# A change to a kernel

A Trainium2 kernel in raw Bass. Each change is traced through the code before it is run; then its result is given, and at the end why.

## The inputs

From the reference program:

~~~python
kernel_name = 'mk_seq_postln_d4_jaxref_r8_6464d3'
~~~

The reference program's inputs, by name, type and shape:

~~~text
L0_attn_x: float32 [1, 1024, 256]
L0_attn_w_project: float32 [768, 256]
L0_attn_w_out: float32 [256, 256]
L0_ffn_w_gate: int8 [256, 1024]
L0_ffn_w_up: int8 [256, 1024]
L0_ffn_w_down: int8 [1024, 256]
L0_ffn_s_gate: float32 [1024]
L0_ffn_s_up: float32 [1024]
L0_ffn_s_down: float32 [256]
L1_attn_Wq: float32 [256, 256]
L1_attn_Wk: float32 [256, 64]
L1_attn_Wv: float32 [256, 64]
L1_attn_Wo: float32 [256, 256]
L1_attn_lam: float32 [16]
L1_ffn_gate_weight: float32 [8, 256]
L1_ffn_gate_w: float32 [8, 176, 256]
L1_ffn_up_w: float32 [8, 176, 256]
L1_ffn_down_w: float32 [8, 256, 176]
L1_ffn_sh_gate_w: float32 [352, 256]
L1_ffn_sh_up_w: float32 [352, 256]
L1_ffn_sh_down_w: float32 [256, 352]
L2_attn_w_qkv: float32 [256, 768]
L2_attn_w_out: float32 [256, 256]
L2_ffn_weight: float32 [256, 256]
L2_ffn_bias: float32 [256]
L3_attn_Wq: float32 [256, 256]
L3_attn_Wk: float32 [256, 256]
L3_attn_Wv: float32 [256, 256]
L3_attn_Wo: float32 [256, 256]
L3_ffn_W_up: float32 [1024, 256]
L3_ffn_W_gate: float32 [1024, 256]
L3_ffn_W_down: float32 [256, 1024]
~~~

## The kernel

This version passes the check below. Parts that the changes do not touch are left out, as marked.

~~~python
from contextlib import ExitStack
import numpy as np
import concourse.bass as bass
from concourse import mybir
F32 = mybir.dt.float32
BF16 = mybir.dt.bfloat16
F32R = mybir.dt.float32r
I32 = mybir.dt.int32
I8 = mybir.dt.int8
ALU = mybir.AluOpType
ACT = mybir.ActivationFunctionType
AX = mybir.AxisListType
# ... lines 13 to 15 left out
S = 1024
D = 256
NT = S // P
ND = D // P
HALF = 512
TH = HALF // P
NH, HD = 16, 16
HG = 4
NG = NH // HG
STRIP = 32
ROWS = 64
DUP = ROWS // HD
TWO = P // ROWS
# ... lines 29 to 37 left out
KV = 4
WIN = 64
EW = 5
UW = 8
EXPERTS, F_EXP, F_SH = 8, 176, 352
F_MOE = EXPERTS * F_EXP + F_SH
# ... lines 44 to 62 left out
    for at, n in ((C_LOW8, 8), (C_LOW4, 4)):
# ... lines 64 to 93 left out
ATT, WATT, GLU, MOE, BIN, TERN = range(6)
SUBLAYERS = (ATT, GLU, WATT, MOE, ATT, BIN, ATT, TERN)
# ... lines 96 to 106 left out
OUT_FIRST = {ATT: 1, GLU: 1, WATT: 0, MOE: 0, BIN: 1, TERN: 1}
def halves_out(s):
    first = OUT_FIRST[SUBLAYERS[s]]
# ... lines 110 to 112 left out
STAGES = [(0, 0), (0, 1), (1, 1), (2, 1), (3, 1), (3, 0), (2, 0), (1, 0)]
# ... lines 114 to 119 left out
def operands(first, second):
    def build(kind, side, g, half):
        return kind, side, g, half
    early = [build("b", side, 0, first) for side in "qk"] + [build("s", side, 0, first) for side in "qk"] \
        + [build("s", "q", 1, first), ("x1",)] + [build("b", side, 0, second) for side in "qk"] \
        + [build("s", side, 0, second) for side in "qk"] + [build("s", "k", 1, first)]
    late = [("v", k) for k in range(TH)] + [build("s", side, 1, second) for side in "qk"]
    for pair in ((0, 1), (1, 1)):
# ... lines 128 to 147 left out
def attention_plan(s):
    clock, plan, done, bases = Clock(), [], {}, []
    first, second = halves_in(s)
# ... lines 151 to 163 left out
    def issue(item):
# ... lines 165 to 185 left out
        elif kind == "pv":
            clock.tensor(start, 2 * clock.SWITCH + 1.675 * columns(item))
            done[item] = clock.pe
            if item[3] == TH * (item[2] + 1) - 1:
                acc = ("acc",) + item[1:3]
# ... lines 191 to 229 left out
    def ready(item):
# ... lines 231 to 258 left out
        if kind == "proj":
            return max(done[("outT",)], clock.r[0])
        if kind == "new":
            return done["norm"]
        if kind == "x1":
            return max(6500, clock.e[0])
        if kind == "b":
# ... lines 266 to 269 left out
            return max(clock.e[0], done.get(("x1",), 0) if item[3] == second else 0)
        if kind == "s":
            return max(clock.e[0], done[("b", item[1], item[2] // 2, item[3])])
        if kind == "v":
            return max(clock.e[0], done[("x1",)])
        if kind == "suffix":
            return None if ("v", TH - 1) not in done else max(clock.r[0], done[("v", TH - 1)])
    while build or units or exps or pvs or turns or accs or out:
# ... lines 278 to 280 left out
        for rank, queue in ((-9000, turns), (-200, pvs), (-500, accs), (-400, out), (-300, extra), (None, exps),
                            (None, units), (800, build)):
            if queue:
                at = ready(queue[0])
                if at is not None:
                    if rank is None:
                        rank = (clock.act if queue is exps else clock.dve - LEAN) - max(clock.pe, at)
                    found.append([at, rank, queue])
        if build and found[-1][2] is build:
            need = [x for x in wanted(units[0]) if x[0] == "s"] if units else []
            late = [("v", pvs[0][3] // 2)] if all(("exp",) + pvs[0][1:] + (i,) in done for i in range(TWO)) else []
            if any(x not in done for x in need + late):
# ... lines 293 to 296 left out
    if s == 4:
        at = plan.index(("accT",) + STAGES[-3])
        plan[at:at] = [("weights", n) for n in range(6)]
    return plan
W_SOON, W_LATE = halves_in(SUBLAYERS.index(WATT))
W_OUT, W_END = halves_out(SUBLAYERS.index(WATT))
assert (W_SOON, W_LATE) == (W_END, W_OUT) == (1, 0)
# ... lines 304 to 339 stand in the diff
            plan.append(("proj", step[6]))
        if k >= 3:
            plan.append(("uT", k - 3))
        if 3 in step:
            plan.append(("accT", step[3]))
        if 4 in step:
            plan.append(("outT", step[4]))
    last = NT - 1
    tail = [("pv", last), ("proj", last - 1), ("acc", last), ("norm", 0, 0), ("norm", 0, 1), ("accT", last), ("outT", last),
            ("norm", 0, 2), ("proj", last), ("new",), ("norm", 1, 0), ("norm", 1, 1), ("norm", 1, 2)]
    assert all(plan.count((kind, n)) == 1 for kind, top in (("pv", 7), ("acc", 7), ("accT", 7), ("outT", 7), ("proj", 6))
               for n in range(top))
    return early, before, plan + tail
PLANS = {s: attention_plan(s) for s, kind in enumerate(SUBLAYERS) if kind == ATT}
W_EARLY, W_BEFORE, W_PLAN = windowed_plan()
# ... lines 355 to 360 stand in the diff
R_ATT = sum({"max": 2, "accT": 1, "proj": 1}.get(item[0], 0) for item in PLANS[0]) + TH
E_OF = {"b": 1, "v": 1, "s": 1, "mT": 1, "exp": 1, "x1": ND, "outT": ND, "new": ND}
BASES = {s: [item for item in plan if item[0] == "b"] for s, plan in PLANS.items()}
DIAGS = [(g, qh, kb, i) for g, qh in STAGES for kb in range(qh * TH, (qh + 1) * TH) for i in range(2)]
E_BY = {s: {item: sum(E_OF.get(x[0], 0) for x in plan[:n + 1]) for n, item in enumerate(plan)}
        for s, plan in PLANS.items()}
def e_after(s, item):
    plan = PLANS[s]
    return e_before(s) + E_BY[s][item] - (0 if s else ND * (plan.index(item) >= plan.index(("x1",))))
R_GLU = 2 * NF + NT
# ... lines 371 to 377 stand in the diff
    with ExitStack() as ctx:
        def sb(name, shape, dt=F32):
            return ctx.enter_context(nc.sbuf_tensor(name, shape, dt))
        def sem(name):
            return ctx.enter_context(nc.semaphore(name))
        with nc.sbuf_tensor("QO", [P, NH * S], BF16) as QO, \
                nc.sbuf_tensor("KO", [P, NH * S], BF16) as KO, \
                nc.sbuf_tensor("PB", [P, 2 * HG * HALF], F32) as PB, \
                nc.sbuf_tensor("parts", [P, 2, 3, S], BF16) as parts, \
                nc.sbuf_tensor("WF", [P, 2 * ND * F_MOE], F32) as WF:
            pass
        QO_r, KO_r = sb("QO_r", [P, NH * S // 2], F32R), sb("KO_r", [P, NH * S // 2], F32R)
        PB_r = sb("PB_r", [P, 2 * HG * HALF], F32R)
        parts_r = sb("parts_r", [P, 3 * S], F32R)
        WF_r = sb("WF_r", [P, 2 * ND * F_MOE], F32R)
        X = sb("X", [P, NT, D])
        xT = sb("xT", [P, ND, S])
# ... lines 395 to 397 left out
        acc = sb("acc", [P, 2, HALF])
# ... lines 399 to 406 left out
        sel_r = sb("sel_r", [P, 3 * TWO, P], F32R)
# ... lines 408 to 426 left out
        qd, kd = (t[:, :].rearrange("p (g n) -> p g n", g=NH // TWO) for t in (QO_r, KO_r))
        base = parts_r[:, :].rearrange("p (r k n) -> p r k n", r=RING, k=2)
        tri = cst[:, C_MASK:C_MASK + HALF]
        kw_op = KO[:, 0:KV * (WIN + S)].rearrange("p (h n) -> p h n", h=KV)
        q_two = QO[:, :].rearrange("p (g i x n) -> p g x i n", g=NG, i=TWO, x=TWO)
        k_two = KO[:, 0:KV * (WIN + S)].rearrange("p (i x n) -> p x i n", i=TWO, x=TWO)
        sel_w = junk[:, :, :].rearrange("p b n -> p (b n)").rearrange("p (s k x c) -> p s k x c", s=2, k=3, x=TWO)
# ... lines 434 to 436 left out
        pb = PB[:, :].rearrange("p (b h n) -> p b h n", b=2, h=HG)
        sg = PB[:, 0:4 * HALF].rearrange("p (b n) -> p b n", b=4)
        sgu = PB[:, 4 * HALF:7 * HALF].rearrange("p (b n) -> p b n", b=3)
        raw = PB[:, :].bitcast(I8)
        selF = A[0:3 * NEXP1, :, :].rearrange("p t n -> p (t n)")[:, 0:NF_MOE * P]
        selb = acc[0:3 * NEXP1, :, :].rearrange("p b n -> p (b n)").bitcast(BF16)[:, 0:NF_MOE * P]
        tt = cst[:, C_WMASK:C_WMASK + HALF]
        big = rest[:, 0, 0:D]
        carry = rest[:, 1, 0:D]
        rank = PB[:, 6 * HALF:8 * HALF].rearrange("p (b n) -> p b n", b=2)
        pf = parts[:, :, :, :].rearrange("p b k n -> p (b k n)").bitcast(F32)
# ... lines 448 to 454 stand in the diff
        v_back = V[:, NT * KV:2 * NT * KV, :].rearrange("p (t h) c -> p t h c", t=NT)
        gu = WF[:, 0:2 * ND * F].rearrange("p (c k f) -> p c k f", c=ND, k=2)
        wd = WF[:, 2 * ND * F:2 * ND * F + NF * D].rearrange("p (f n) -> p f n", f=NF)
        gu_r = WF_r[:, 0:2 * ND * F].rearrange("p (c k f) -> p c k f", c=ND, k=2)
        wd_r = WF_r[:, 2 * ND * F:2 * ND * F + NF * D].rearrange("p (f n) -> p f n", f=NF)
        hid_k = [t[:, :].rearrange("p (k f n) -> p k f n", k=2, f=NF) for t in (QO_r, KO_r)]
        x_k = [[t.rearrange("p (k c n) -> p k c n", k=2, c=ND) for t in (a, b)]
               for a, b in ((pf[:, 0:2 * S], parts_r[:, 0:2 * S]), (PB[:, 2 * S:4 * S], PB_r[:, 2 * S:4 * S]))]
        gu_moe = WF[:, :].rearrange("p (c k f) -> p c k f", c=ND, k=2)
# ... lines 464 to 472 left out
        pair = [ctx.enter_context(nc.psum_tensor(f"pair{i}", [P, 2, HALF], F32)) for i in range(2)]
        pvb = ctx.enter_context(nc.psum_tensor("pvb", [P, HALF], F32))
        r_full, r_free = sem("r_full"), sem("r_free")
# ... lines 476 to 483 left out
        ld_watt, ld_rope, ld_moe, ld_moed = sem("ld_watt"), sem("ld_rope"), sem("ld_moe"), sem("ld_moed")
# ... lines 485 to 492 left out
        pv_done = sem("pv_done")
        acc_ready = sem("acc_ready")
        em_ready = sem("em_ready")
        xn_ready = sem("xn_ready")
        wm_ready = sem("wm_ready")
        logit_max = sem("logit_max")
        logit_exp = sem("logit_exp")
# ... lines 500 to 505 stand in the diff
        v_there, v_moved = sem("v_there"), sem("v_moved")
        ratio_ready = sem("ratio_ready")
        bin_ready = sem("bin_ready")
        abs_ready = sem("abs_ready")
        tern_scale = sem("tern_scale")
# ... lines 511 to 518 left out
        ACC0 = {0: 0, 2: 8, 4: 16, 6: 24}
        PV0 = {0: 0, 2: 48, 4: 56, 6: 104}
        block = ctx.enter_context(nc.Block())
        @block.sync
        def _(sp):
            def load(dst, src, s):
                sp.dma_start(dst, src).then_inc(s, 16)
            load(xT[:, :, 0:HALF], t_in["xT"][:, :, 0:HALF], ld_x)
            load(WA[0][:, :], t_in["w_att0"], ld_x)
            load(y_f[:, :, :].rearrange("p b n -> p (b n)")[:, 0:3 * TWO * P], t_in["pick"], ld_pick)
            load(xT[:, :, HALF:S], t_in["xT"][:, :, HALF:S], ld_x1)
            load(cst[:, :], t_in["cst"], ld_cst)
            load(X[:, :, :], t_in["x"], ld_res)
            load(raw[:, 0:ND * 2 * F].bitcast(I32), t_in["glu_gu"], ld_glu)
            load(raw[:, ND * 2 * F:ND * 2 * F + NF * D].bitcast(I32), t_in["glu_d"], ld_glu)
            load(sdown[:, :], t_in["glu_sd"].partition_broadcast(P), ld_glu)
            load(WA[1][:, 0:ND * 960], t_in["w_watt"], ld_watt)
            load(WB[:, :, :], t_in["bin_w"], ld_bin)
            load(biasB[:, :], t_in["bin_b"].partition_broadcast(P), ld_bin)
            for s in range(len(SUBLAYERS)):
                if s == 1:
                    sp.wait_ge(xn_ready, NT)
                    load(rope, t_in["rope"], ld_rope)
                    load(junk[:, :, :].rearrange("p b n -> p (b n)").bitcast(I32), t_in["sel_w"], ld_rope)
                if s == 3:
                    sp.wait_ge(xn_ready, 3 * NT)
                    load(selF[:, :], t_in["sel"], ld_sel)
                    load(wd_moe, t_in["moe_d"], ld_moed)
                    load(WA[1][:, :], t_in["w_att3"], ld_att3)
                if s == 4:
                    sp.wait_ge(mp_ready, len(STAGES) + 2)
# ... lines 550 to 556 stand in the diff
                    v_from, v_to = (v.rearrange("p t h c -> p (t h c)") for v in (v_own, v_back))
# ... lines 558 to 563 stand in the diff
                sp.dma_start(x_out[:, sl, :], X[:, sl, :]).then_inc(stored, 16)
            sp.wait_ge(stored, 32)
        ternary_pieces = [(k, gu[:, c, k, lo:lo + HALF], gu_r[:, c, k, lo:lo + HALF])
                          for k in range(2) for c in range(ND) for lo in (0, HALF)] \
            + [(2, WF[:, lo:lo + HALF], WF_r[:, lo:lo + HALF])
               for lo in range(2 * ND * F, 2 * ND * F + NF * D, HALF)]
        @block.gpsimd
        def _(pool):
# ... lines 572 to 581 left out
            def last_bits(s):
                for i in range(2 * NF):
                    n = 2 * NF * int(s > 1) + i
                    pool.wait_ge(h_first, n + 1)
                    pool.tensor_tensor(hid_k[i // NF][:, 1, i % NF, :], rest[:, i % 2, :], acc[:, i % 2, :], ALU.subtract)\
                        .then_inc(h_last, 1)
            def causal_half(s, item):
                _, g, qh, kb, i = item
# ... lines 590 to 597 left out
            def ternary():
                for k, w, w_r in ternary_pieces:
                    step(pool.tensor_scalar(tt[:, :], w, tern[:, 6 + k:7 + k], 1.0, ALU.is_gt, ALU.mult))
                    yield
                    step(pool.tensor_scalar(w, w, tern[:, 9 + k:10 + k], 1.0, ALU.is_lt, ALU.mult))
# ... lines 603 to 639 left out
            pool.memset(kw_op[:, :, 0:WIN], 0.0).then_inc(k_ones, 1)
            pool.wait_ge(k_ones, 1)
            pool.memset(v_back[0:WIN, 0, :, :], 0.0).then_inc(w_blank, 1)
# ... lines 643 to 670 left out
        def _(act):
# ... lines 672 to 677 left out
            def copy_transposed(half):
                for c in range(ND):
                    ps = e_slot()
                    act.activation(xT[:, c, half * HALF:(half + 1) * HALF], ps[:, 0, :], ACT.Copy).then_inc(e_free, 1)
            def cast_constants():
                act.wait_ge(ld_cst, 16)
                act.activation(idb[:, :], idf, ACT.Copy).then_inc(cast_ready, 1)
                act.activation(wmaskb[:, :, :], cst[:, C_WMASK:C_WMASK + 2 * P].rearrange("p (k n) -> p k n", k=2), ACT.Copy)\
                    .then_inc(cast_ready, 1)
            def attention(s):
                scale = 1.0 / 32 if s == LAST_ATT else 0.25
                a = a_of(s)
                n_acc = ACC0[s]
# ... lines 691 to 697 left out
                for item in PLANS[s]:
# ... lines 699 to 703 left out
                    if item[0] == "b":
# ... lines 705 to 707 left out
                        act.activation(y_f[:, n_base % 2, :], ps, ACT.Copy)
                        act.activation(base[:, n_base % RING, 0, :], ps, ACT.Copy).then_inc(e_free, 1)
                        n_base += 1
                    if item[0] == "s":
                        _, side, g, half = item
                        to = qd if side == "q" else kd
                        act.activation(to[:, TWO * g:TWO * g + TWO, half * HALF:(half + 1) * HALF], e_slot()[:, :, :],
                                       ACT.Copy).then_inc(e_free, 1)
                    if item[0] == "mT":
                        _, g, qh = item
                        n = len(STAGES) * a + STAGES.index((g, qh))
                        if s == LAST_ATT:
                            ts = slice(qh * TH, (qh + 1) * TH)
                            act.wait_ge(mp_ready, n + 1)
                            act.activation(em[:, n % 4, ts, :], nm[:, n % 2, ts, :], ACT.Exp, scale=scale)\
                                .then_inc(em_ready, 1)
                        act.activation(ms[:, n % 2, :], e_slot()[:, 0, :], ACT.Copy).then_inc(e_free, 1)
                    if item[0] == "exp":
                        _, g, qh, kb, i = item
# ... lines 727 to 730 left out
                        if st >= 2 and i == 0:
                            act.wait_ge(pv_done, PV0[s] + st - 1)
# ... lines 733 to 735 left out
                    if item[0] == "acc":
                        _, g, qh = item
                        act.wait_ge(pv_done, PV0[s] + STEP[g, qh, TH * (qh + 1) - 1] + 1)
                        act.activation(acc[:, n_acc % 2, :], pvb[:, :], ACT.Copy).then_inc(acc_ready, 1)
                        n_acc += 1
                    if item[0] == "v":
                        _, k = item
                        act.wait_ge(v_blank, {0: 2, 4: 3, 6: 3}[s])
                        act.activation(v_all[:, 2 * k:2 * k + 2, :, 0:HD],
                                       e_slot()[:, 0, :].rearrange("p (t h d) -> p t h d", t=2, d=HD), ACT.Copy)\
                            .then_inc(e_free, 1)
                    if item[0] in ("outT", "new"):
                        copy_transposed(halves_out(s)[0])
                copy_transposed(halves_out(s)[1])
            def highest(i):
                rows = P if W_HALVES[i][0] < 2 else KV * HD
# ... lines 752 to 758 stand in the diff
                        return q_two[:, g, x, :, half * HALF:(half + 1) * HALF]
                    return k_two[:, x, :, WIN + half * HALF:WIN + (half + 1) * HALF]
                for item in W_BEFORE:
                    if item[0] == "R" and item[2]:
# ... lines 763 to 773 stand in the diff
                            act.wait_ge(r_full, uses_of_r(k - EW))
                        for z in range(2):
                            act.wait_ge(wmax_ready, 2 * k + z + 1)
                            for hh in range(HG):
                                last = act.activation(ew[k % EW][:, z, hh, :], slot[:, z, hh * P:(hh + 1) * P], ACT.Exp,
# ... lines 779 to 788 stand in the diff
                def typed(i):
                    act.wait_ge(h_first, n_hid + i + 1)
                    act.activation(hid_k[i // nf][:, 0, i % nf, :], acc[:, i % 2, :], ACT.Copy).then_inc(h_typed, 1)
                for i in range(2 * nf):
                    fc = i % nf
# ... lines 794 to 797 left out
                    if i == LEAD - 1:
                        copy_transposed(halves_in(s)[1])
                        if SUBLAYERS[s] == MOE:
# ... lines 801 to 803 left out
                            act.activation(selb[:, :], selF[:, :], ACT.Copy).then_inc(cast_ready, 1)
# ... lines 805 to 832 left out
        def _(dve):
            r_used = 0
            steps = 0
            def r_slot():
                nonlocal r_used
                r_used += 1
                dve.wait_ge(r_full, r_used)
                return bank[(r_used - 1) % 3]
            def r_done(ins):
                ins.then_inc(r_free, 1)
# ... lines 843 to 874 left out
            def normalise(s, k, which=(0, 1, 2)):
# ... lines 876 to 891 left out
                if 2 in which:
                    for t in range(t0, t0 + TH):
                        dve.tensor_scalar(X[:, t, :], X[:, t, :], mv[:, t, 0:1], lnv[:, 1, t - t0:t - t0 + 1],
                                          ALU.subtract, ALU.mult).then_inc(xn_ready, 1)
                    dve.wait_ge(xn_ready, NT * s + TH * (k + 1))
            def prepare_weights(n):
# ... lines 898 to 904 left out
                if n == 1:
# ... lines 906 to 908 left out
                    dve.tensor_tensor(WB[:, :, :], WB[:, :, :], carry[:, :].unsqueeze(1).to_broadcast([P, ND, D]),
                                      ALU.mult).then_inc(bin_ready, 1)
# ... lines 911 to 917 left out
                if n == 5:
# ... lines 919 to 924 left out
                    dve.tensor_tensor(tern[:, 13:14], tern[:, 4:5], tern[:, 5:6], ALU.mult).then_inc(tern_scale, 1)
# ... lines 926 to 929 left out
            def maximum(b, t, c, j):
                n = min((t + 1) * P - c * HALF, HALF)
                ps = r_slot()
                to = pmx[:, b, c, t, j:j + 1]
# ... lines 934 to 938 left out
            def attention(s):
# ... lines 940 to 944 left out
                for item in PLANS[s]:
# ... lines 946 to 957 left out
                    if item[0] == "max":
                        _, g, t, c, i = item
# ... lines 960 to 963 left out
                    if item[0] == "m":
                        _, g, qh = item
                        n = STAGES.index((g, qh))
                        b = n % 2
                        ts = slice(qh * TH, (qh + 1) * TH)
# ... lines 969 to 981 left out
                    if item[0] == "accT":
                        _, g, qh = item
                        t0 = qh * TH
                        if s == LAST_ATT:
                            dve.wait_ge(em_ready, STAGES.index((g, qh)) + 1)
# ... lines 987 to 992 left out
                        if s != LAST_ATT:
                            step(dve.reciprocal(inv, ps[:, :, :, HD]))
                            r_done(dve.tensor_tensor(o, ps[:, :, :, 0:HD], wide, ALU.mult))
                        else:
                            e = em[:, STAGES.index((g, qh)) % 4, t0:t0 + TH, :]
# ... lines 998 to 1001 left out
                            step(dve.tensor_tensor(den, e, cnt, ALU.mult))
                            step(dve.tensor_tensor(den, ps[:, :, :, HD], den, ALU.add))
                            step(dve.reciprocal(inv, den))
                            step(dve.tensor_tensor(num, w, e.unsqueeze(3).to_broadcast([P, TH, HG, HD]), ALU.mult))
                            step(dve.tensor_tensor(num, ps[:, :, :, 0:HD], num, ALU.add))
                            r_done(dve.tensor_tensor(o, num, wide, ALU.mult))
                    if item[0] == "proj":
# ... lines 1009 to 1015 left out
            def rotate(i, k):
                tile, half = W_HALVES[i]
                rows, sc = (P, SUB ** -0.5) if tile < 2 else (KV * HD, 1.0)
                x = w_buf[i % 2]
                if i == 1 and k == 0:
                    dve.wait_ge(h_last, 2 * NF)
                if i >= 2 and k == (tile == 2):
                    dve.wait_ge(w_lo, i - 1)
                cols = slice(half * HALF, (half + 1) * HALF)
                if tile < 2:
                    r_done(dve.scalar_tensor_tensor(x[0:rows, k, :], r_slot()[0:rows, :], sc,
                                                    rope[0:rows, k, cols], ALU.mult, ALU.mult))
                else:
                    ps = r_slot()
                    step(dve.tensor_tensor(x[0:rows, 0, :], ps[0:rows, :], rope[0:rows, 0, cols], ALU.mult))
                    r_done(dve.tensor_tensor(x[0:rows, 1, :], ps[rows:P, :], rope[rows:P, 1, cols], ALU.mult))
                if k:
                    r_wait()
                    dve.tensor_tensor(x[0:rows, 0, :], x[0:rows, 0, :], x[0:rows, 1, :], ALU.add).then_inc(w_rows, 1)
                    turned.append(i)
            def middle(i):
                rows = P if W_HALVES[i][0] < 2 else KV * HD
                dve.wait_ge(w_hi, i + 1)
                x, left = (w_buf[i % 2][0:rows, k, :] for k in range(2))
# ... lines 1040 to 1050 stand in the diff
                    r_done(dve.tensor_copy(dst, r_slot()[:, 0:TH * KV * HD].rearrange("p (t h d) -> p t h d", t=TH, h=KV)))
                    r_wait()
                    dve.nop().then_inc(v_there, 1)
                def ratio(k):
                    t, g = UNITS[k]
                    b = k % 4
# ... lines 1057 to 1059 left out
                    dve.wait_ge(w_free, w_banks(("S", k)))
                    step(dve.reciprocal(cc[:, b, 0, :], r12[:, t, heads, 1]))
                    dve.tensor_tensor(cc[:, b, 1, :], cc[:, b, 0, :], r12[:, t, heads, 0], ALU.mult).then_inc(ratio_ready, 1)
                for item in W_PLAN:
                    if item[0] == "S":
                        k = item[1]
                        n = w_banks(item)
                        for z in range(2):
                            dve.wait_ge(w_full, n - 1 + z)
                            dve.tensor_reduce(nm2[:, (2 * k + z) % 4, :],
                                              pair[(n // 2 - 1) % 2][:, z, :].rearrange("p (h n) -> p h n", h=HG),
                                              AX.X, ALU.max, negate=True).then_inc(wmax_ready, 1)
                    if item[0] in ("S", "flush") and 1 <= item[1] <= len(UNITS):
# ... lines 1073 to 1095 stand in the diff
                        ps = r_slot()[:, :].rearrange("p (h g c) -> p h g c", h=HG, g=KV)
                        den = rc[:, 0, :].rearrange("p (h g) -> p h g", g=KV)
                        inv = rc[:, 1, :].rearrange("p (h g) -> p h g", g=KV)
                        r1 = r12[:, t, :, 0].rearrange("p (g h) -> p h g", g=KV)
                        o = A[:, A_AT[item[1] % 4], :].rearrange("p (g h d) -> p h g d", g=KV, h=HG)
                        step(dve.scalar_tensor_tensor(den, r1, 1e-6, ps[:, :, :, HD], ALU.mult, ALU.add))
                        step(dve.reciprocal(inv, den))
                        r_done(dve.tensor_tensor(o, ps[:, :, :, 0:HD],
                                                 inv.unsqueeze(3).to_broadcast([P, HG, KV, HD]), ALU.mult))
                    if item[0] == "outT":
                        t = T_ORDER[item[1]]
                        r_done(dve.tensor_copy(xT[:, :, t * P:(t + 1) * P],
                                               r_slot()[:, 0:ND * P].rearrange("p (c n) -> p c n", c=ND)))
                    if item[0] == "proj":
                        residual(s, T_ORDER[item[1]])
                    if item[0] == "norm":
                        normalise(s, item[1], item[2:])
            def ranked(x, n, low, k):
# ... lines 1114 to 1121 left out
                step(dve.tensor_tensor(eq, eq, lower, ALU.mult))
# ... lines 1123 to 1127 left out
            def route():
# ... lines 1129 to 1131 left out
                r_done(dve.tensor_tensor(wm[:, 0, :, :], ps, top.unsqueeze(2).to_broadcast([P, NT, EXPERTS]),
# ... lines 1133 to 1196 left out
                def rows(fc):
                    return P if fc < nf - 1 else F_MOE - P * (nf - 1)
# ... lines 1199 to 1237 left out
        def _(pe):
# ... lines 1239 to 1241 left out
            def r_slot():
                nonlocal r_used
                r_used += 1
                if r_used > 3:
                    pe.wait_ge(r_free, r_used - 3)
                return bank[(r_used - 1) % 3]
# ... lines 1248 to 1267 left out
            def new_x(s, half):
                pe.wait_ge(xn_ready, NT * s + TH * (halves_out(s).index(half) + 1))
                transpose_half(X, half)
                x_at[half] = e_used
            def project_tile(t, w):
                ps = r_slot()
                over_width(ps[:, 0:D], lambda c: xT[:, c, t * P:(t + 1) * P], lambda c: w[:, c, :]).then_inc(r_full, 1)
# ... lines 1275 to 1285 left out
            def attention(s):
# ... lines 1287 to 1289 left out
                for item in PLANS[s]:
                    if item == ("weights", 1):
                        pe.wait_ge(v_blank, 2)
                        pe.wait_ge(abs_ready, 1)
                        over_width(r_slot()[:, 0:D], lambda c: ones[:, :], lambda c: rest[:, c, 0:D]).then_inc(r_full, 1)
                    if item == ("weights", 5):
                        pe.wait_ge(abs_ready, 2)
                        pe.matmul(r_slot()[:, 0:3], ones[:, :], tern[:, 0:3], start=True, stop=True).then_inc(r_full, 1)
                    if item[0] == "suffix":
# ... lines 1299 to 1304 left out
                        pe.matmul(ps[:, D:2 * D], ones[:, :], v, start=True, stop=True).then_inc(r_full, 1)
                    if item[0] == "b":
                        _, side, hi, half = item
# ... lines 1308 to 1311 left out
                    if item[0] == "s":
                        _, side, g, half = item
# ... lines 1314 to 1338 left out
                    if item[0] == "mT":
                        _, g, qh = item
# ... lines 1341 to 1348 left out
                    if item[0] == "max":
                        _, g, t, c, i = item
# ... lines 1351 to 1353 left out
                        for j in range(TWO):
                            rows = slice(j * ROWS, (j + 1) * ROWS)
                            pe.matmul(r_slot()[:, 0:n], qd[rows, TWO * g + i, t * P:(t + 1) * P],
                                      kd[rows, TWO * g + i, c * HALF:c * HALF + n], start=True, stop=True).then_inc(r_full, 1)
                    if item[0] == "exp":
                        _, g, qh, kb, i = item
# ... lines 1360 to 1374 left out
                    if item[0] == "pv":
                        _, g, qh, kb = item
                        st = STEP[g, qh, kb]
                        q0, n = span(qh, kb)
                        n_acc = ACC0[s] + STAGES.index((g, qh))
                        if kb == 0 and n_acc:
                            pe.wait_ge(acc_ready, n_acc)
                        pe.wait_ge(e_free, max(e_at[g, qh, kb], e_after(s, ("v", kb // 2))))
                        if (g, qh, kb, 1) in DIAGS:
                            pe.wait_ge(causal, len(DIAGS) * a + DIAGS.index((g, qh, kb, 1)) + 1)
# ... lines 1385 to 1388 left out
                        last.then_inc(pv_done, 1)
                    if item[0] == "accT":
                        _, g, qh = item
                        n = ACC0[s] + STAGES.index((g, qh))
                        pe.wait_ge(acc_ready, n + 1)
# ... lines 1394 to 1396 left out
                        last.then_inc(r_full, 1)
# ... lines 1398 to 1401 left out
                    if item[0] == "proj":
# ... lines 1403 to 1408 left out
            def x_there(half):
                if half == W_SOON:
# ... lines 1411 to 1413 left out
            def tile_rows(i, k):
                tile, half = W_HALVES[i]
                at = tile * P + k * D if tile < 2 else 2 * D
                x_there(half)
                w = w_att(SUBLAYERS.index(WATT), at, P)
                ps = r_slot()
                over_width(ps[:, :], lambda c: w[:, c, :],
                           lambda c: xT[:, c, half * HALF:(half + 1) * HALF]).then_inc(r_full, 1)
            def windowed(s):
                assert e_used == e_before(s)
                def v_tiles(half):
                    w = w_att(s, 2 * D + 2 * KV * HD, KV * HD)
                    x_there(half)
                    ps = r_slot()
                    for k in range(TH):
                        t = half * TH + k
                        last = over_width(ps[:, k * KV * HD:(k + 1) * KV * HD], lambda c: xT[:, c, t * P:(t + 1) * P],
                                          lambda c: w[:, c, :])
                    last.then_inc(r_full, 1)
                def spread(item, ps):
                    side, g, x, half = item
                    at = w_tile(("s",) + item)
                    pe.wait_ge(ld_rope, 32)
                    pe.wait_ge(w_lo, at + 1)
                    last = [None] * TWO
                    for k in range(3):
                        for i in range(TWO):
                            r0 = ((g % 2 * TWO if side == "q" else 0) + i) * STRIP
                            last[i] = pe.matmul(ps[i], sel_w[r0:r0 + STRIP, ("q", "k").index(side), k, x, :],
# ... lines 1443 to 1451 stand in the diff
                        tile_rows(*item[1:])
                    if item[0] == "v":
                        v_tiles(item[1])
                    if item[0] == "s":
                        ps = e_slot()
                        spread(item[1:], [ps[:, i, :] for i in range(TWO)])[-1].then_inc(e_full, 1)
# ... lines 1458 to 1461 left out
                for item in W_PLAN:
                    if item[0] == "R":
                        tile_rows(*item[1:])
                    if item[0] == "v":
                        v_tiles(item[1])
                    if item[0] == "x1":
                        pe.wait_ge(xn_ready, NT * (s - 1) + 2 * TH)
                        for c in range(ND):
                            transpose_tiles(r_slot(), X, W_LATE, c).then_inc(r_full, 1)
# ... lines 1471 to 1484 stand in the diff
                            ps = pair[(n // 2 - 1) % 2][:, z, :]
                            pe.matmul(ps.rearrange("p (h n) -> p h n", h=HG), idb[:, :],
                                      wmaskb[:, int(t == 0):int(t == 0) + 1, :].to_broadcast([P, HG, P]), start=True, stop=False)
                            rows = slice(z * WIN, (z + 1) * WIN)
                            for hh in range(HG):
                                for side in range(2):
                                    at = t * P + side * WIN
                                    last = pe.matmul(ps[side * WIN:(side + 1) * WIN, hh * P:(hh + 1) * P],
                                                     q_op[rows, g * HG + hh, at:at + WIN], kw_op[rows, g, at:at + P],
                                                     start=False, stop=(hh == HG - 1))
                            last.then_inc(w_full, 1)
                    if item[0] == "uT":
# ... lines 1497 to 1501 left out
                        last.then_inc(r_full, 1)
                        assert r_used == uses_of_r(k)
                        uT_at[k] = r_used
                    if item[0] == "pv":
                        n = item[1]
                        t = T_ORDER[n]
                        if n == 0:
# ... lines 1509 to 1519 stand in the diff
                        n = ACC0[s] + item[1]
                        pe.wait_ge(acc_ready, n + 1)
                        ps = r_slot()
                        for hh in range(HG):
                            last = pe.transpose(ps[:, hh * P:(hh + 1) * P], acc[:, n % 2, hh * P:(hh + 1) * P], idf)
                        last.then_inc(r_full, 1)
                        acc_at[item[1]] = r_used
                    if item[0] == "outT":
# ... lines 1528 to 1532 left out
                        last.then_inc(r_full, 1)
                        out_at[n] = r_used
                    if item[0] == "proj":
                        pe.wait_ge(r_free, out_at[item[1]])
                        project_tile(T_ORDER[item[1]], w_att(s, 704, D))
# ... lines 1538 to 1540 left out
            def short_ffn(s):
# ... lines 1542 to 1544 left out
                def gate_up(half, chunks):
# ... lines 1546 to 1548 left out
                    for fc in chunks:
# ... lines 1550 to 1553 left out
                        for side in range(2):
# ... lines 1555 to 1559 left out
                            last.then_inc((e_full, r_full)[side], 1)
                def down(half):
# ... lines 1562 to 1564 left out
                    for k in range(TH):
                        ps = r_slot()
                        at = k * P
# ... lines 1568 to 1571 left out
                        last.then_inc(r_full, 1)
# ... lines 1573 to 1581 left out
            def moe(s):
                assert e_used == e_before(s)
                nf = NF_MOE
                pe.wait_ge(ld_moe, 16)
                def rows(fc):
                    return P if fc < nf - 1 else F_MOE - P * (nf - 1)
# ... lines 1588 to 1595 left out
                def up(i):
                    project(r_slot(), 1, i).then_inc(r_full, 1)
                def weights(i):
# ... lines 1599 to 1601 left out
                    pe.matmul(r_slot()[0:n, :], selb[:, fc * P:fc * P + n],
                              wT[0:3 * NEXP1, half * HALF:(half + 1) * HALF], start=True, stop=True).then_inc(r_full, 1)
                def down(k):
                    pe.wait_ge(r_free, r_used)
                    for t in range(TH):
                        ps = r_slot()
                        at = t * P
# ... lines 1609 to 1612 left out
                        last.then_inc(r_full, 1)
                first, second = halves_in(s)
# ... lines 1615 to 1624 left out
                last.then_inc(r_full, 1)
# ... lines 1626 to 1632 left out
                last.then_inc(r_full, 1)
# ... lines 1634 to 1649 left out
            for s in range(len(SUBLAYERS)):
# ... lines 1651 to 1661 left out
                else:
                    pe.wait_ge(bin_ready, 1)
                    first, second = halves_in(s)
# ... lines 1665 to 1711 left out
def kernel(**inputs):
# ... lines 1713 to 1717 left out
    t_in = {k: nc.dram_tensor("in_" + k, a.shape, mybir.dt.from_np(a.dtype), kind="ExternalInput").ap()
# ... lines 1719 to 1722 left out
~~~

## The check

Each version is built for the chip and then run in the instruction-level simulator with its race detector on. The run must end, and the outputs must be finite and agree with the reference within bounds. A version can fail by a data race, a semaphore race, a deadlock, NaN or inf, wrong values, a read of memory that it has not written, or a refusal by the build. The simulator fills memory that was never written with NaN and refuses most reads of bytes that still belong to an earlier tile.

## Change 1, to the kernel above

~~~diff
--- before.py
+++ after.py
@@ -304,36 +304,31 @@
 W_HALVES = [(tile, half) for half in (W_SOON, W_LATE) for tile in (2, 0, 1)]
 T_ORDER = [TH + 1, TH + 2, TH + 3, 0, 1, 2, 3, TH]
 A_AT = (2, 3, 6, 7)
-def uT_slot(k):
-    t, g = UNITS[k]
-    return (NG * T_ORDER.index(t) + g) % UW
-def two_tiles(a, b):
-    return [(t, g) for pair in ((0, 1), (2, 3)) for t in (a, b) for g in pair]
-def one_tile(t):
-    return [(t, g) for g in range(NG)]
-UNITS = two_tiles(TH + 1, TH + 2) + one_tile(TH + 3) + two_tiles(0, 1) + one_tile(2) + one_tile(3) + one_tile(TH)
+def tiles(*ts):
+    return [(t, g) for g in range(NG) for t in ts]
+UNITS = tiles(TH + 1, TH + 2, TH + 3) + tiles(0, 1) + tiles(2) + tiles(3) + tiles(TH)
 LAST_UNIT = [max(k for k, u in enumerate(UNITS) if u[0] == t) for t in T_ORDER]
+PV_AT = [last + 1 + {1: 1, 2: 2, 4: 1}.get(n, 0) for n, last in enumerate(LAST_UNIT)]
 def windowed_plan():
     def rows(side, g, half):
         return [("s", side, g, x, half) for x in range(TWO)]
     def later(side, g, half):
         return [("q", side, g, x, half) for x in range(TWO)]
     early = [("R", 0, 1), ("R", 1, 0), ("R", 1, 1)]
-    before = rows("k", 0, W_SOON) + rows("q", 0, W_SOON) + rows("q", 1, W_SOON) + [("R", 2, 0), ("R", 2, 1), ("v", W_SOON)]
+    before = rows("k", 0, W_SOON) + rows("q", 0, W_SOON) + rows("q", 1, W_SOON)
     k_late, q_late = later("k", 0, W_LATE), [later("q", g, W_LATE) for g in range(NG)]
-    late = {0: [("x1",)], 2: later("q", 2, W_SOON), 3: later("q", 3, W_SOON), 4: [("R", 3, 1)], 5: [("v", W_LATE)],
-            6: [("R", 4, 0)], 7: [("R", 4, 1)], 8: k_late[:1], 9: k_late[1:], 10: q_late[0], 11: q_late[1],
-            12: [("R", 5, 0)], 13: [("R", 5, 1)], 14: q_late[2], 15: q_late[3]}
+    q_soon = [later("q", g, W_SOON) for g in range(NG)]
+    late = {0: [("R", 2, 0)], 1: [("R", 2, 1)], 2: [("x1",)], 3: q_soon[2][:1], 4: q_soon[2][1:] + [("R", 3, 1)],
+            5: q_soon[3][:1] + [("v", W_SOON)], 6: q_soon[3][1:] + [("R", 4, 0)], 7: [("R", 4, 1), ("v", W_LATE)],
+            8: k_late[:1] + [("R", 5, 0)], 9: k_late[1:] + [("R", 5, 1)], 10: q_late[0], 11: q_late[1][:1], 12: q_late[1][1:],
+            13: q_late[2][:1], 14: q_late[2][1:], 15: q_late[3][:1], 16: q_late[3][1:]}
     plan = []
     for k in range(len(UNITS) + 3):
-        if k < len(UNITS):
-            plan.append(("S", k))
-            plan += late.get(k, [])
-        else:
-            plan.append(("flush", k))
-        step = {k - 3 - last: n for n, last in enumerate(LAST_UNIT)}
+        step = {k - 2 - at: n for n, at in enumerate(PV_AT)}
+        plan.append(("S" if k < len(UNITS) else "flush", k))
         if 2 in step:
             plan.append(("acc", step[2]))
+        plan += late.get(k, [])
         if 1 in step:
             plan.append(("pv", step[1]))
         if 6 in step:
@@ -355,6 +350,9 @@
 W_RING = [item for item in W_PLAN if item[0] == "S"]
 def w_banks(item):
     return 2 * (W_RING.index(item) + 1)
+W_RING_AT = [n for n, item in enumerate(W_PLAN) if item[0] in ("S", "flush")][:len(UNITS) + 1]
+W_ROWS = [item for item in W_PLAN if item[0] == "q"]
+W_COPIED = {x[1:3] + x[4:]: n + 1 for n, x in enumerate(W_ROWS)}
 def w_tile(item):
     _, side, g, x, half = item
     return W_HALVES.index((2 if side == "k" else g // 2, half))
@@ -371,7 +369,7 @@
 def uses_of_r(gi):
     n = R_ATT + R_GLU
     for item in W_EARLY + W_BEFORE + W_PLAN:
-        n += {"R": 1, "v": 1, "x1": ND, "q": 2, "uT": 1, "accT": 1, "outT": 1, "proj": 1}.get(item[0], 0)
+        n += {"R": 1, "v": 1, "x1": ND, "q": 1, "uT": 1, "accT": 1, "outT": 1, "proj": 1}.get(item[0], 0)
         if item == ("uT", gi):
             return n
 def build(nc, t_in, out):
@@ -448,7 +446,11 @@
         wsuf = WA[0][:, 0:NT * D].rearrange("p (t n) -> p t n", t=NT)
         spare = KO[:, KV * (WIN + S):].bitcast(F32)
         ew = [spare[:, i * 2 * HALF:(i + 1) * 2 * HALF].rearrange("p (z h n) -> p z h n", z=2, h=HG) for i in range(EW)]
-        uT = PB[:, :].rearrange("p (b n) -> p b n", b=UW)
+        uT_early, uT_later = (t.rearrange("p (b n) -> p b n", n=HALF) for t in (WF[:, 0:3 * NG * HALF], PB[:, :]))
+        def uT(k):
+            t, g = UNITS[k]
+            n = T_ORDER.index(t)
+            return uT_early[:, NG * n + g, :] if n < 3 else uT_later[:, (NG * (n - 3) + g) % UW, :]
         rope = A[:, :, :].rearrange("p t n -> p (t n)").rearrange("p (k n) -> p k n", k=2)
         w_buf = (y_f, rest)
         v_own = V[:, 0:NT * KV, :].rearrange("p (t h) c -> p t h c", t=NT)
@@ -500,6 +502,7 @@
         wmax_ready = sem("wmax_ready")
         u_ready = sem("u_ready")
         w_full, w_free = sem("w_full"), sem("w_free")
+        row_full, row_free = sem("row_full"), sem("row_free")
         w_rows = sem("w_rows")
         w_hi, w_mid, w_lo = sem("w_hi"), sem("w_mid"), sem("w_lo")
         w_blank = sem("w_blank")
@@ -550,7 +553,6 @@
                     load(WF[:, 0:2 * ND * F + NF * D], t_in["tern_w"], ld_tern)
                 if SUBLAYERS[s] == WATT:
                     sp.wait_ge(xn_ready, 2 * NT)
-                    load(WF[:, :], t_in["moe_gu"], ld_moe)
                     load(WA[0][:, :], t_in["w_att2"], ld_att2)
                     sp.wait_ge(v_there, 2)
                     sp.wait_ge(w_blank, 1)
@@ -558,6 +560,8 @@
                     row = KV * STRIP
                     load(v_to[WIN:P, :], v_from[0:WIN, :], v_moved)
                     load(v_to[0:WIN, row:], v_from[WIN:P, 0:(NT - 1) * row], v_moved)
+                    sp.wait_ge(pv_done, PV0[s] + 3)
+                    load(WF[:, :], t_in["moe_gu"], ld_moe)
             for k, half in enumerate(halves_out(len(SUBLAYERS) - 1)):
                 sp.wait_ge(xn_ready, NT * (len(SUBLAYERS) - 1) + TH * (k + 1))
                 sl = slice(half * TH, (half + 1) * TH)
@@ -752,7 +756,6 @@
                 act.wait_ge(w_rows, i + 1)
                 act.activation(piece[0:rows, i % 4, 0, :], w_buf[i % 2][0:rows, 0, :], ACT.Copy).then_inc(w_hi, 1)
             def windowed(s):
-                n_acc = ACC0[s]
                 def spread_to(item):
                     _, side, g, x, half = item
                     if side == "q":
@@ -763,11 +766,25 @@
                         highest(item[1])
                     if item[0] == "s":
                         act.activation(spread_to(item), e_slot()[:, :, :], ACT.Copy).then_inc(e_free, 1)
-                for item in W_PLAN:
+                def row_copied(item):
+                    _, side, g, x, half = item
+                    act.wait_ge(row_full, W_ROWS.index(item) + 1)
+                    to = q_two[:, g, x, 1, half * HALF:(half + 1) * HALF] if side == "q" \
+                        else k_two[:, x, 1, WIN + half * HALF:WIN + (half + 1) * HALF]
+                    act.activation(to, pvb[:, :], ACT.Copy).then_inc(row_free, 1)
+                def acc_copied(n):
+                    act.wait_ge(pv_done, PV0[s] + n + 1)
+                    act.activation(acc[:, (ACC0[s] + n) % 2, :], pvb[:, :], ACT.Copy).then_inc(acc_ready, 1)
+                for at, item in enumerate(W_PLAN):
                     if item[0] == "R" and item[2]:
                         highest(item[1])
                     if item[0] == "S":
                         k = item[1]
+                        for early in W_PLAN[at + 1:W_RING_AT[k + 1]]:
+                            if early[0] == "acc":
+                                acc_copied(early[1])
+                            if early[0] == "q":
+                                row_copied(early)
                         t, g = UNITS[k]
                         slot = pair[(w_banks(item) // 2 - 1) % 2]
                         if k >= EW:
@@ -779,10 +796,8 @@
                                                       bias=nm2[:, (2 * k + z) % 4, hh:hh + 1],
                                                       accum_out=r12[:, t, g * HG + hh, z:z + 1])
                             last.then_inc(w_free, 1)
-                    if item[0] == "acc":
-                        act.wait_ge(pv_done, PV0[s] + item[1] + 1)
-                        act.activation(acc[:, n_acc % 2, :], pvb[:, :], ACT.Copy).then_inc(acc_ready, 1)
-                        n_acc += 1
+                    if item[0] == "acc" and at > W_RING_AT[-1]:
+                        acc_copied(item[1])
                     if item[0] == "new":
                         copy_transposed(W_OUT)
             def ffn(s, nf, gate_scale, n_hid=None):
@@ -1040,11 +1055,10 @@
                 step(dve.tensor_tensor(left, x, piece[0:rows, i % 4, 0, :], ALU.subtract))
                 dve.tensor_copy(piece[0:rows, i % 4, 1, :], left).then_inc(w_mid, 1)
             def windowed(s):
-                def rows_copied(side, g, x, half):
-                    for i in range(TWO):
-                        to = q_two[:, g, x, i, half * HALF:(half + 1) * HALF] if side == "q" \
-                            else k_two[:, x, i, WIN + half * HALF:WIN + (half + 1) * HALF]
-                        r_done(dve.tensor_copy(to, r_slot()[:, :]))
+                def row_copied(side, g, x, half):
+                    to = q_two[:, g, x, 0, half * HALF:(half + 1) * HALF] if side == "q" \
+                        else k_two[:, x, 0, WIN + half * HALF:WIN + (half + 1) * HALF]
+                    r_done(dve.tensor_copy(to, r_slot()[:, :]))
                 def v_tiles(half):
                     dve.wait_ge(w_blank, 1)
                     dst = v_own[:, half * TH:(half + 1) * TH, :, 0:HD]
@@ -1073,23 +1087,17 @@
                         ratio(item[1] - 1)
                     if item[0] == "S" and turned:
                         middle(turned.pop())
-                    if item == ("S", 0):
-                        for first in W_BEFORE:
-                            if first[0] == "R":
-                                rotate(*first[1:])
-                            if first[0] == "v":
-                                v_tiles(first[1])
                     if item[0] == "R":
                         rotate(*item[1:])
                     if item[0] == "x1":
                         for c in range(ND):
                             r_done(dve.tensor_copy(xT[:, c, W_LATE * HALF:(W_LATE + 1) * HALF], r_slot()[:, :]))
                     if item[0] == "q":
-                        rows_copied(*item[1:])
+                        row_copied(*item[1:])
                     if item[0] == "v":
                         v_tiles(item[1])
                     if item[0] == "uT":
-                        r_done(dve.tensor_scalar(uT[:, uT_slot(item[1]), :], r_slot()[:, :], -1.0, 0.0, ALU.mult, ALU.max))
+                        r_done(dve.tensor_scalar(uT(item[1]), r_slot()[:, :], -1.0, 0.0, ALU.mult, ALU.max))
                     if item[0] == "accT":
                         t = T_ORDER[item[1]]
                         r_wait()
@@ -1443,9 +1451,15 @@
                                                 piece[r0:r0 + STRIP, at % 4, k, :], start=(k == 0), stop=(k == 2))
                     return last
                 q_at = {}
+                n_pv = n_rows = 0
                 def q_rows(item):
-                    for last in spread(item[1:], [r_slot()[:, :] for _ in range(TWO)]):
-                        last.then_inc(r_full, 1)
+                    n = W_ROWS.index(item)
+                    if n:
+                        pe.wait_ge(row_free, n)
+                    pe.wait_ge(acc_ready, ACC0[s] + n_pv)
+                    first, second = spread(item[1:], [r_slot()[:, :], pvb[:, :]])
+                    first.then_inc(r_full, 1)
+                    second.then_inc(row_full, 1)
                     q_at[item[1], item[2], item[4]] = r_used
                 for item in W_BEFORE:
                     if item[0] == "R":
@@ -1471,14 +1485,17 @@
                         x_late_at.append(r_used)
                     if item[0] == "q":
                         q_rows(item)
+                        n_rows += 1
                     if item[0] == "S":
                         k = item[1]
                         t, g = UNITS[k]
                         n = w_banks(item)
                         if ("q", g, t // TH) in q_at:
                             pe.wait_ge(r_free, q_at["q", g, t // TH])
+                            pe.wait_ge(row_free, W_COPIED["q", g, t // TH])
                         if t <= TH:
                             pe.wait_ge(r_free, q_at["k", 0, W_LATE])
+                            pe.wait_ge(row_free, W_COPIED["k", 0, W_LATE])
                         for z in range(2):
                             if n > 4:
                                 pe.wait_ge(w_free, n - 5 + z)
@@ -1509,11 +1526,14 @@
                             pe.wait_ge(v_there, 2)
                             pe.wait_ge(v_moved, 32)
                         pe.wait_ge(acc_ready, ACC0[s] + n)
+                        if n_rows:
+                            pe.wait_ge(row_free, n_rows)
+                        n_pv += 1
                         pe.wait_ge(r_free, uT_at[LAST_UNIT[n]])
                         for side, v in enumerate((v_back, v_own)):
                             for g in range(NG):
                                 o = pvb[g * STRIP:(g + 1) * STRIP, :].rearrange("p (j k q) -> p k j q", j=HG, k=2)
-                                u = uT[:, (NG * n + g) % UW, :].rearrange("p (j k q) -> p k j q", j=HG, k=2)
+                                u = uT(UNITS.index((t, g))).rearrange("p (j k q) -> p k j q", j=HG, k=2)
                                 last = pe.matmul(o[:, side], v[:, t, g, :], u[:, side], start=True, stop=True)
                         last.then_inc(pv_done, 1)
                     if item[0] == "accT":
~~~

### Trace

1. Hunks in order.
- UNITS goes g-major within tile groups, PV_AT is new, and `uT_slot` is removed.
- R2 and `v` move from W_BEFORE into `late`.
- W_RING_AT, W_ROWS and W_COPIED are added. uses_of_r counts 1 per "q".
- uT is split over WF[0:6144] and PB.
- Semaphores row_full and row_free are added.
- The moe_gu load moves behind pv_done.
- ACT gets `row_copied` (from pvb) and look-ahead for acc and q.
- DVE copies one row per q, and its ("S",0) block goes.
- PE sends the second row to pvb, with new waits at q, S and pv.

2. Plan numbers. UNITS: tiles 5,6,7 take k=0..11, tiles 0,1 take 12..19, tile 2 takes 20..23, tile 3 takes 24..27, tile 4 takes 28..31. LAST_UNIT = 9,10,11,18,19,23,27,31. PV_AT = 10,12,14,19,21,24,28,32.
- pv is at PV_AT+3: 13,15,17,22,24,27,31, tail.
- acc: 14,16,18,23,25,28,32, tail.
- accT: 15,17,19,24,26,29,33. outT: 16,18,20,25,27,30,34.
- proj: 18,20,22,27,29,32, and the seventh falls at 36, which the tail supplies as `("proj", last - 1)`.
The count assertion holds. uT(9) is in step 12, before pv0 in 13; uT(23) is in 26, before pv5 in 27.

3. Do rows exist before S reads them? q2 soon is in steps 3,4 and first read by S6 (g=2). q3 soon is in 5,6 and read by S9. Late k is in 8,9, q0 late in 10, and S12 reads both. q1 late (11,12) is read by S14, q2 (13,14) by S16, q3 (15,16) by S18. Tile 5 reads padded keys from 640, i.e. actual 576, inside the soon half. Tile 4 needs late keys, and `t <= TH` takes that wait. PE waits r_free at q_at for the DVE half and `row_free, W_COPIED[...]` for the ACT half. W_COPIED keys x[1:3]+x[4:] are (side,g,half), and the later x overwrites the earlier, so both rows are covered.

4. Rotation pipeline for R2. DVE rotate(2,0) is in step 0, (2,1) in step 1, and middle(2) at S2. ACT highest(2) follows exp S1, so w_hi=3 comes before DVE needs it without needing S2. q2 in step 3 waits w_lo 3. R3 is in step 4 with middle at S5, and the late k wait w_lo 4 is in step 8. R4 finishes in 7 with middle at S8, and q0 late in 10 waits w_lo 5. R5 finishes in 9 with middle at S10, and q2 late in 13 waits w_lo 6. Pool's low-piece loop is left out; the pattern of R inside W_PLAN was there already for R3 to R5.
w_buf: rotate(2,0) waits w_lo 1, rotate(4,0) waits w_lo 3, rotate(5,0) waits w_lo 4, each meaning item i-2 is finished. piece[i%4] is reused for i=4,5 only. Their last readers are PE matmuls of W_BEFORE, ahead of R4/R5 in PE order, and the writes follow those r_full counts.

5. Removed ("S",0) block. W_BEFORE now holds only "s" items, so the block would have done nothing. The `v` items are served by DVE's "v" branch and PE's "v" branch in steps 5 and 7. v_there reaches 2 in step 7, SP issues the moves, and pv0 in 13 waits v_moved 32. x1 in step 2 precedes R3 and v late, which need `x_there`.

6. r bank counts. A q item takes one r_slot on PE, one on DVE, and 1 in uses_of_r, so the PE assertion `r_used == uses_of_r(k)` and the ACT wait agree.

7. pvb sharing. First q (step 3): n=0, so only acc_ready ≥ 8, the last ACT copy of sublayer 0. Next q: row_free ≥ 1. Step 13: q2[0] is row 11, then pv0 waits row_free ≥ 11. Step 14: PE's q waits acc_ready ≥ 9; ACT handles acc0 then q before exp S14, the plan order. Step 15: q3[0] waits acc_ready ≥ 9, then pv1 waits row_free 13. Step 16: acc1 gives 10, q3[1] waits 10. Step 17: pv2 waits row_free 14, the total. No PE write to pvb is open against an ACT read. The Trainium skill's PSUM page warns about engines meeting in one bank; these waits separate them. `spread` opens two groups, but in two banks, so one start does not clear the other's bits. row_full is attached to the last matmul into pvb.

8. Can the ACT look-ahead deadlock? Before exp S k, ACT waits for q of step k or pv of step k-1. PE's S k needs w_free n-5+z = exp of S(k-2). The q needs DVE frees and w_lo from earlier steps. DVE's ratio(k-1) needs exp S(k-1), already past. highest(i) sits after exp of its own step, and its rows need PE's R after q in that step, which ACT has copied by then. The exp S k wait on uT(k-5) is in step k-2. Nothing waits for exp S k itself. W_RING_AT has 33 entries, so index k+1=32 exists for S31. acc at 14..28 is taken in look-ahead; acc6 in step 32 and the tail acc have at > W_RING_AT[-1]. Each acc is copied exactly once.

9. acc ring. acc(n) overwrites n-2. pv2 (17) follows accT0 (15), pv3 (22) follows accT1 (17), pv7 follows accT5 (29). The pv_done wait orders the ACT write behind those PE reads, since the tensor page says matmuls complete in program order.

10. uT storage. Early: 3*4*512=6144 of WF's 2*2*1760=7040, slots used once. Later: tile 2 reuses slots 0..3 from step 23, after pv3 in 22; tile 3 reuses 4..7 from 27, after pv4 in 24; tile 4 reuses 0..3 from 31, after pv5 in 27. DVE's write waits r_full of a transpose behind those pvs on PE. Both F32 views match the former operand type. Does the early write to WF meet GLU weights? DVE has finished the GLU norm, which needed the last GLU down matmuls, before uT(0).

11. moe_gu load. SP waits pv_done ≥ 48+3, so tiles 5,6,7 have been read; DVE's writes precede through `r_free, uT_at[LAST_UNIT[n]]`. With g-major order the last unit of each tile is g=3, and DVE works in order, so all four g are covered. v moves are issued earlier on SP, so pv0 is not starved. PE in moe still waits `ld_moe, 16`. Any Pool or ACT use of that semaphore during WATT is left out.

12. A and rope. accT0 writes A rows from step 15; the last rope read is R5 in step 9, also on DVE. A_AT reuse: outT0 (16) precedes accT4 (26). xT tile 5 is rewritten in 16, after the last projection in step 9.

13. Weighing: the riskiest access is the second row in pvb beside pv, closed by `pe.wait_ge(acc_ready, ACC0[s] + n_pv)` and `pe.wait_ge(row_free, n_rows)`. The overlay of uT on WF is closed by the pv_done wait. Residual doubt lies in the unseen Pool loop. The forecast is a pass.

Verdict before the run: it passes the check (chance of passing: 83 in 100).

### Result

The version passed the check. It also gave the right result on a Trainium2 chip.

## Why change 1 passed

A near version deadlocked:

~~~text
DeadlockException: Deadlock detected!
simulate(): machine quiescent with 15 timeline(s) still parked — deadlock:
  Core 0: PE waits for ACT, ACT waits for PE.
  Core 0: PE is stuck at I-8595 (EventSemaphore, just before kernel.py:1452): acc_ready (Sem130) is 8 and must be >= 9. ACT I-1590 (Activation, kernel.py:801) would add 1, but comes 10 instructions after I-1577, where ACT is stuck; 23 more instructions would 
~~~

From that version to this one (the hunks that bear on the fault; one other is left out):

~~~diff
--- before.py
+++ after.py
@@ -325,12 +325,9 @@
     plan = []
     for k in range(len(UNITS) + 3):
-        if k < len(UNITS):
-            plan.append(("S", k))
-            plan += late.get(k, [])
-        else:
-            plan.append(("flush", k))
         step = {k - 2 - at: n for n, at in enumerate(PV_AT)}
+        plan.append(("S" if k < len(UNITS) else "flush", k))
         if 2 in step:
             plan.append(("acc", step[2]))
+        plan += late.get(k, [])
         if 1 in step:
             plan.append(("pv", step[1]))
@@ -354,4 +351,5 @@
 def w_banks(item):
     return 2 * (W_RING.index(item) + 1)
+W_RING_AT = [n for n, item in enumerate(W_PLAN) if item[0] in ("S", "flush")][:len(UNITS) + 1]
 W_ROWS = [item for item in W_PLAN if item[0] == "q"]
 W_COPIED = {x[1:3] + x[4:]: n + 1 for n, x in enumerate(W_ROWS)}
@@ -776,4 +773,7 @@
                         else k_two[:, x, 1, WIN + half * HALF:WIN + (half + 1) * HALF]
                     act.activation(to, pvb[:, :], ACT.Copy).then_inc(row_free, 1)
+                def acc_copied(n):
+                    act.wait_ge(pv_done, PV0[s] + n + 1)
+                    act.activation(acc[:, (ACC0[s] + n) % 2, :], pvb[:, :], ACT.Copy).then_inc(acc_ready, 1)
                 for at, item in enumerate(W_PLAN):
                     if item[0] == "R" and item[2]:
@@ -781,9 +781,9 @@
                     if item[0] == "S":
                         k = item[1]
-                        for row in W_PLAN[at + 1:]:
-                            if row[0] == "S":
-                                break
-                            if row[0] == "q":
-                                row_copied(row)
+                        for early in W_PLAN[at + 1:W_RING_AT[k + 1]]:
+                            if early[0] == "acc":
+                                acc_copied(early[1])
+                            if early[0] == "q":
+                                row_copied(early)
                         t, g = UNITS[k]
                         slot = pair[(w_banks(item) // 2 - 1) % 2]
@@ -797,8 +797,6 @@
                                                       accum_out=r12[:, t, g * HG + hh, z:z + 1])
                             last.then_inc(w_free, 1)
-                    if item[0] == "acc":
-                        act.wait_ge(pv_done, PV0[s] + item[1] + 1)
-                        act.activation(acc[:, n_acc % 2, :], pvb[:, :], ACT.Copy).then_inc(acc_ready, 1)
-                        n_acc += 1
+                    if item[0] == "acc" and at > W_RING_AT[-1]:
+                        acc_copied(item[1])
                     if item[0] == "new":
                         copy_transposed(W_OUT)
~~~

The easiest place to break is step 14, where `pvb` passes from pv0 to a spread row. The PE's second row waits `pe.wait_ge(acc_ready, ACC0[s] + n_pv)`, which is 8 + 1 = 9, so ACT must first copy pv0's result.

The near version put `late` before `acc` in the plan. Its look-ahead before exp S14 took only "q" items. ACT therefore entered `row_copied` and waited for `row_full` 12, while the copy that raises `acc_ready` came after that row copy and exp S14. The PE would send row 12 only at 9. The message shows this: `acc_ready` is 8, it must be >= 9, and ACT's adding instruction comes 10 after the stuck one. It does not name ACT's semaphore; `row_full` is likely.

Here `plan += late.get(k, [])` follows `acc`. ACT walks `W_PLAN[at + 1:W_RING_AT[k + 1]]` and runs `acc_copied` before `row_copied`. The accumulator copy needs only pv0 of step 13. The guard `at > W_RING_AT[-1]` leaves acc6 and the tail to be copied once each.

The rule comes from the code: on an in-order engine, the copy that frees a shared bank must precede the wait for that bank's next contents. The PSUM page's ban on two engines in one bank and quadrant is one reason why the handshake is needed.

The trace in hindsight. Step 7 decided it: "ACT handles acc0 then q before exp S14", with step 8 covering the look-ahead bounds. This is exactly the order that the near version lacked.

One sentence of step 8 is false as written: "Nothing waits for exp S k itself." `ratio(k)` waits `w_free` at `w_banks(("S", k))`, and the PE's S(k+2) waits for the same exponentials, as that step's own formula gives. What holds is that the row and accumulator copies taken before exp S k do not depend on it.

The recounted plan steps, the 14 rows and the slot reuse agree with the code. Step 4 rested on Pool's left-out low-piece loop, and step 11 on unseen uses of `ld_moe`. The pass settles both for this run.

To carry over. When one PSUM bank starts to alternate between two producers and one in-order engine empties it, walk that engine's copies in its real order, look-ahead included, against the waits of each refill. Do this at the first step where both kinds of item meet.
